# Head and first-phase schedule: layer-0 query preparation for the later batches, the low-part stacking DMAs for batch 1, and the slots of the shared preparation bank

A Trainium2 kernel in raw Bass, reviewed for correctness before it was run.

## The reference

~~~python
import numpy as np
import jax
import jax.numpy as jnp
def _softmax(x, axis=-1):
    return jax.nn.softmax(x, axis=axis)
def _gelu(x):
    return jax.nn.gelu(x, approximate=True)
def _silu(x):
    return jax.nn.silu(x)
def _sigmoid(x):
    return jax.nn.sigmoid(x)
def _layernorm(x, axis=-1, eps=1e-05):
    m = jnp.mean(x, axis=axis, keepdims=True)
    v = jnp.var(x, axis=axis, keepdims=True)
    return (x - m) / jnp.sqrt(v + eps)
def _scatter_add(tgt, idx, src, axis=0):
    return tgt.at[idx].add(src)
def _segment_sum(src, seg, n):
    return jax.ops.segment_sum(src, seg, n)
kernel_name = 'mk_xattn_ffn_d2_seqx_r8_c9b1b0'
def setup_inputs(seed: int=0):
    np.random.seed(seed)
    _w = jnp.asarray
    def _rec_inputs():
        import jax
        import jax.numpy as jnp
        _rk = jax.random.key(seed)
        x = 7.22e-05 + 1 * jax.random.normal(jax.random.fold_in(_rk, 1), (4, 512, 128), jnp.float32)
        _lenS = 512 - jax.random.randint(jax.random.fold_in(_rk, 7), (4,), 0, max(1, 512 // 4) + 1, jnp.int32)
        _lenS2 = 77 - jax.random.randint(jax.random.fold_in(_rk, 8), (4,), 0, max(1, 77 // 4) + 1, jnp.int32)
        _ctx_768P = jax.random.normal(jax.random.fold_in(_rk, 11), (4, 16, 96), jnp.float32)
        _ctx_768c = jax.random.dirichlet(jax.random.fold_in(_rk, 511), 0.3 * jnp.ones((16,), jnp.float32), (4, 77))
        _ctx_768t = jnp.einsum('bsk,bkd->bsd', _ctx_768c, _ctx_768P)
        _ctx_768t = _ctx_768t * jax.lax.rsqrt(jnp.mean(jnp.square(_ctx_768t)) + 1e-12) * 0.953939
        ctx_768 = -0.000191848 + 0.999787 * (_ctx_768t + 0.3 * jax.random.normal(jax.random.fold_in(_rk, 611), (4, 77, 96), jnp.float32))
        return (x, ctx_768)
    x, ctx_768 = _rec_inputs()
    def _L0_xattn_setup():
        import jax, jax.numpy as jnp
        import numpy as np
        NUM_HEADS = 16
        CLAMP = 10000.0
        key = jax.random.key(seed)
        ks = jax.random.split(key, 8)
        B, Nq, Nkv, Cq, Ckv = (4, 256, 256, 128, 96)
        s_q = 1.0 / np.sqrt(Cq)
        s_kv = 1.0 / np.sqrt(Ckv)
        return {'query': jax.random.normal(ks[0], (B, Nq, Cq), jnp.float32), 'key_value': jax.random.normal(ks[1], (B, Nkv, Ckv), jnp.float32), 'Wq': jax.random.normal(ks[2], (Cq, Cq), jnp.float32) * s_q, 'bq': jnp.zeros((Cq,), jnp.float32), 'Wk': jax.random.normal(ks[3], (Ckv, Cq), jnp.float32) * s_kv, 'bk': jnp.zeros((Cq,), jnp.float32), 'Wv': jax.random.normal(ks[4], (Ckv, Cq), jnp.float32) * s_kv, 'bv': jnp.zeros((Cq,), jnp.float32), 'Wo': jax.random.normal(ks[5], (Cq, Cq), jnp.float32) * s_q, 'bo': jnp.zeros((Cq,), jnp.float32)}
    _L0_xattn_all = _L0_xattn_setup()
    _L0_xattn_in = {k: v for k, v in _L0_xattn_all.items() if k in ('Wq', 'bq', 'Wk', 'bk', 'Wv', 'bv', 'Wo', 'bo')}
    del _L0_xattn_all
    def _L0_ffn_setup():
        import jax, jax.numpy as jnp
        import numpy as np
        D_MODEL = 128
        EXPERT_DIM = 64
        N_EXPERTS = 8
        TOP_K = 2
        def _sq_relu(h):
            return jnp.square(jax.nn.relu(h))
        key = jax.random.key(seed)
        ks = jax.random.split(key, 6)
        s = 0.02
        x = jax.random.normal(ks[0], (2, 256, D_MODEL), dtype=jnp.float32)
        Ws1 = jax.random.normal(ks[1], (D_MODEL, EXPERT_DIM), dtype=jnp.float32) * s
        Ws2 = jax.random.normal(ks[2], (EXPERT_DIM, D_MODEL), dtype=jnp.float32) * s
        W1 = jax.random.normal(ks[3], (N_EXPERTS, D_MODEL, EXPERT_DIM), dtype=jnp.float32) * s
        W2 = jax.random.normal(ks[4], (N_EXPERTS, EXPERT_DIM, D_MODEL), dtype=jnp.float32) * s
        Wr = jax.random.normal(ks[5], (D_MODEL, N_EXPERTS), dtype=jnp.float32) * s
        return {'x': x, 'Ws1': Ws1, 'Ws2': Ws2, 'W1': W1, 'W2': W2, 'Wr': Wr}
    _L0_ffn_all = _L0_ffn_setup()
    _L0_ffn_in = {k: v for k, v in _L0_ffn_all.items() if k in ('Ws1', 'Ws2', 'W1', 'W2', 'Wr')}
    del _L0_ffn_all
    def _L1_xattn_setup():
        import jax, jax.numpy as jnp
        import numpy as np
        B, LQ, LK = (4, 256, 256)
        D1, D2, H = (128, 96, 128)
        key = jax.random.key(seed)
        ks = jax.random.split(key, 9)
        s1, s2, sh = (1.0 / np.sqrt(D1), 1.0 / np.sqrt(D2), 1.0 / np.sqrt(H))
        return {'query': jax.random.normal(ks[0], (B, LQ, D1), jnp.float32), 'key': jax.random.normal(ks[1], (B, LK, D2), jnp.float32), 'value': jax.random.normal(ks[2], (B, LK, D2), jnp.float32), 'Wq': jax.random.normal(ks[3], (D1, H), jnp.float32) * s1, 'bq': jax.random.normal(ks[4], (H,), jnp.float32) * s1, 'Wk': jax.random.normal(ks[5], (D2, H), jnp.float32) * s2, 'bk': jax.random.normal(ks[6], (H,), jnp.float32) * s2, 'Wv': jax.random.normal(ks[7], (D2, H), jnp.float32) * s2, 'bv': jax.random.normal(ks[8], (H,), jnp.float32) * s2}
    _L1_xattn_all = _L1_xattn_setup()
    _L1_xattn_in = {k: v for k, v in _L1_xattn_all.items() if k in ('Wq', 'bq', 'Wk', 'bk', 'Wv', 'bv')}
    del _L1_xattn_all
    def _L1_ffn_setup():
        import jax, jax.numpy as jnp
        import numpy as np
        CAPACITY_FACTOR = 1.0
        key = jax.random.key(seed)
        ks = jax.random.split(key, 5)
        B, S, D, E, F = (2, 256, 128, 8, 512)
        x = jax.random.normal(ks[0], (B, S, D), dtype=jnp.float32)
        Ws = jax.random.normal(ks[1], (D, E), dtype=jnp.float32) * (1.0 / np.sqrt(D))
        bs = jnp.zeros((E,), dtype=jnp.float32)
        W1 = jax.random.normal(ks[2], (E, D, F), dtype=jnp.float32) * (1.0 / np.sqrt(D))
        b1 = jnp.zeros((E, F), dtype=jnp.float32)
        W2 = jax.random.normal(ks[3], (E, F, D), dtype=jnp.float32) * (1.0 / np.sqrt(F))
        b2 = jnp.zeros((E, D), dtype=jnp.float32)
        return {'x': x, 'Ws': Ws, 'bs': bs, 'W1': W1, 'b1': b1, 'W2': W2, 'b2': b2}
    _L1_ffn_all = _L1_ffn_setup()
    _L1_ffn_in = {k: v for k, v in _L1_ffn_all.items() if k in ('Ws', 'bs', 'W1', 'b1', 'W2', 'b2')}
    del _L1_ffn_all
    return {'x': x, 'ctx_768': ctx_768, 'L0_xattn_Wq': _L0_xattn_in['Wq'], 'L0_xattn_bq': _L0_xattn_in['bq'], 'L0_xattn_Wk': _L0_xattn_in['Wk'], 'L0_xattn_bk': _L0_xattn_in['bk'], 'L0_xattn_Wv': _L0_xattn_in['Wv'], 'L0_xattn_bv': _L0_xattn_in['bv'], 'L0_xattn_Wo': _L0_xattn_in['Wo'], 'L0_xattn_bo': _L0_xattn_in['bo'], 'L0_ffn_Ws1': _L0_ffn_in['Ws1'], 'L0_ffn_Ws2': _L0_ffn_in['Ws2'], 'L0_ffn_W1': _L0_ffn_in['W1'], 'L0_ffn_W2': _L0_ffn_in['W2'], 'L0_ffn_Wr': _L0_ffn_in['Wr'], 'L1_xattn_Wq': _L1_xattn_in['Wq'], 'L1_xattn_bq': _L1_xattn_in['bq'], 'L1_xattn_Wk': _L1_xattn_in['Wk'], 'L1_xattn_bk': _L1_xattn_in['bk'], 'L1_xattn_Wv': _L1_xattn_in['Wv'], 'L1_xattn_bv': _L1_xattn_in['bv'], 'L1_ffn_Ws': _L1_ffn_in['Ws'], 'L1_ffn_bs': _L1_ffn_in['bs'], 'L1_ffn_W1': _L1_ffn_in['W1'], 'L1_ffn_b1': _L1_ffn_in['b1'], 'L1_ffn_W2': _L1_ffn_in['W2'], 'L1_ffn_b2': _L1_ffn_in['b2']}
def reference(x, ctx_768, L0_xattn_Wq, L0_xattn_bq, L0_xattn_Wk, L0_xattn_bk, L0_xattn_Wv, L0_xattn_bv, L0_xattn_Wo, L0_xattn_bo, L0_ffn_Ws1, L0_ffn_Ws2, L0_ffn_W1, L0_ffn_W2, L0_ffn_Wr, L1_xattn_Wq, L1_xattn_bq, L1_xattn_Wk, L1_xattn_bk, L1_xattn_Wv, L1_xattn_bv, L1_ffn_Ws, L1_ffn_bs, L1_ffn_W1, L1_ffn_b1, L1_ffn_W2, L1_ffn_b2):
    import jax
    import jax.numpy as jnp
    def _L0_xattn_ref(query, key_value, Wq, bq, Wk, bk, Wv, bv, Wo, bo):
        import jax, jax.numpy as jnp
        import numpy as np
        NUM_HEADS = 16
        CLAMP = 10000.0
        B, Nq, Cq = query.shape
        Nkv = key_value.shape[1]
        H = NUM_HEADS
        D = Cq // H
        scale = D ** (-0.5)
        q = (query @ Wq + bq).reshape(B, Nq, H, D).transpose(0, 2, 1, 3)
        k = (key_value @ Wk + bk).reshape(B, Nkv, H, D).transpose(0, 2, 1, 3)
        v = (key_value @ Wv + bv).reshape(B, Nkv, H, D).transpose(0, 2, 1, 3)
        attn = jnp.einsum('bhqd,bhkd->bhqk', q, k) * scale
        attn = jnp.clip(attn, -CLAMP, CLAMP)
        attn = jax.nn.softmax(attn, axis=-1)
        attn = jnp.where(jnp.any(jnp.isnan(attn)), jnp.asarray(1.0 / Nkv, attn.dtype), attn)
        x = jnp.einsum('bhqk,bhkd->bqhd', attn, v).reshape(B, Nq, Cq)
        return x @ Wo + bo
    def _L0_ffn_ref(x, Ws1, Ws2, W1, W2, Wr):
        import jax, jax.numpy as jnp
        import numpy as np
        D_MODEL = 128
        EXPERT_DIM = 64
        N_EXPERTS = 8
        TOP_K = 2
        def _sq_relu(h):
            return jnp.square(jax.nn.relu(h))
        shape = x.shape
        xf = x.reshape(-1, D_MODEL)
        out_shared = _sq_relu(xf @ Ws1) @ Ws2
        logits = xf @ Wr
        top_vals, top_idx = jax.lax.top_k(logits, TOP_K)
        rw = jax.nn.softmax(top_vals.astype(jnp.float32), axis=-1).astype(x.dtype)
        onehot = jax.nn.one_hot(top_idx, N_EXPERTS, dtype=x.dtype)
        prob = jnp.einsum('tk,tke->te', rw, onehot)
        prob = jnp.trunc(prob)
        h = _sq_relu(jnp.einsum('td,edf->tef', xf, W1))
        y = jnp.einsum('tef,efd->ted', h, W2)
        out_routed = jnp.einsum('ted,te->td', y, prob)
        return (out_shared + out_routed).reshape(shape)
    def _L1_xattn_ref(query, key, value, Wq, bq, Wk, bk, Wv, bv):
        import jax, jax.numpy as jnp
        import numpy as np
        B, LQ, LK = (4, 256, 256)
        D1, D2, H = (128, 96, 128)
        q = jnp.einsum('bqd,dh->bqh', query, Wq) + bq
        k = jnp.einsum('bkd,dh->bkh', key, Wk) + bk
        v = jnp.einsum('bkd,dh->bkh', value, Wv) + bv
        scores = jnp.einsum('bqh,bkh->bqk', q, k)
        weights = jax.nn.softmax(scores, axis=-1)
        return jnp.einsum('bqk,bkh->bqh', weights, v)
    def _L1_ffn_ref(x, Ws, bs, W1, b1, W2, b2):
        import jax, jax.numpy as jnp
        import numpy as np
        CAPACITY_FACTOR = 1.0
        B, S, D = x.shape
        E = Ws.shape[1]
        N = B * S
        k = int(CAPACITY_FACTOR * N / E)
        xf = x.reshape(N, D)
        route_prob = jax.nn.softmax(xf @ Ws + bs, axis=-1).T
        route_vals, routes = jax.lax.top_k(route_prob, k)
        xin = xf[routes]
        h = jax.nn.gelu(jnp.einsum('ekd,edf->ekf', xin, W1) + b1[:, None, :])
        out = jnp.einsum('ekf,efd->ekd', h, W2) + b2[:, None, :]
        out = out * route_vals[..., None]
        final = jnp.zeros((N, D), dtype=x.dtype).at[routes.reshape(-1)].add(out.reshape(-1, D))
        return final.reshape(B, S, D)
    x = x + _L0_xattn_ref(_layernorm(x, axis=-1), ctx_768, L0_xattn_Wq, L0_xattn_bq, L0_xattn_Wk, L0_xattn_bk, L0_xattn_Wv, L0_xattn_bv, L0_xattn_Wo, L0_xattn_bo)
    x = x + _L0_ffn_ref(_layernorm(x, axis=-1), L0_ffn_Ws1, L0_ffn_Ws2, L0_ffn_W1, L0_ffn_W2, L0_ffn_Wr)
    x = x + _L1_xattn_ref(_layernorm(x, axis=-1), ctx_768, ctx_768, L1_xattn_Wq, L1_xattn_bq, L1_xattn_Wk, L1_xattn_bk, L1_xattn_Wv, L1_xattn_bv)
    x = x + _L1_ffn_ref(_layernorm(x, axis=-1), L1_ffn_Ws, L1_ffn_bs, L1_ffn_W1, L1_ffn_b1, L1_ffn_W2, L1_ffn_b2)
    return x
_drawn_inputs = setup_inputs
def setup_inputs(seed=0):
    import zlib
    import numpy as np
    out = dict(_drawn_inputs(seed))
    spreads = {'L0_xattn_bq': (0.0, 0.1),
     'L0_xattn_bk': (0.0, 0.8),
     'L0_xattn_bv': (0.0, 0.1),
     'L0_xattn_bo': (0.0, 0.1),
     'L1_ffn_bs': (0.0, 0.328),
     'L1_ffn_b1': (0.0, 0.458),
     'L1_ffn_b2': (0.0, 0.301)}
    factors = {'L0_ffn_Ws1': 3.21, 'L0_ffn_Ws2': 3.133, 'L1_xattn_bk': 8.0}
    for name, (base, spread) in spreads.items():
        noise = np.random.default_rng([zlib.crc32(name.encode()), seed]).standard_normal(out[name].shape)
        drawn = base * np.exp(spread * noise) if base else spread * noise
        out[name] = jnp.asarray(drawn.astype(out[name].dtype))
    for name, factor in factors.items():
        out[name] = (out[name] * factor).astype(out[name].dtype)
    return out
~~~

## The kernel before

This version passed the check below.

Parts that the change does not touch are left out, as marked.

~~~python
from contextlib import ExitStack
import numpy as np
import concourse.bass as bass
from concourse import mybir
F32 = mybir.dt.float32
BF16 = mybir.dt.bfloat16
F16 = mybir.dt.float16
I32 = mybir.dt.int32
U16 = mybir.dt.uint16
ALU = mybir.AluOpType
ACT = mybir.ActivationFunctionType
X = mybir.AxisListType.X
P = 128
B, T, D = 4, 512, 128
J = T // P
NT = B * J
NK, DC = 77, 96
H = 16
HD = D // H
HK = H * NK
G = 4
GH = H // G
GK = GH * NK
GC = -(-GK // P)
CW = -(-GK // GC)
CH = G * GC
WINDOW = max(c * CW % NK for c in range(GC)) + CW
GD = GH * HD
E, F = 8, 512
FC = F // P
CAP = B * T // E
SH = CAP // P
F0 = 64
EPS = 1e-5
CLAMP = 1e4
PART_MAX = 256.0
ROW = D + E
BITS = 30
HEAD_GROUPS = ((0, 6), (6, 6), (12, 4))
FAST, SLOTS = 2, CH
GROUPS = ((0, 0, 1), (0, 1, 2)) + tuple((e, 0, SH) for e in range(1, E))
NG = len(GROUPS)
WARM = 10
INDEX_GROUPS = ((0, 1), (1, 4), (4, 8))
RK = P // E
LEVELS = 6
ACT_T = B // 2
def chunk_rows(c):
    return min(CW, GK - c * CW)
def index_group(e):
    return [g for g, (e0, e1) in enumerate(INDEX_GROUPS) if e0 <= e < e1][0]
def constants():
    r = np.arange(P)
    ident = np.eye(P, dtype=np.float32)
    head_mask = (r[:, None] // HD == np.arange(H)[None]).astype(np.float32)
    part_mask = (r[:, None] % GD // HD == np.arange(GH)[None]).astype(np.float32)
    rows = np.arange(GC)[None, :, None] * CW + r[:, None, None]
    own_head = (rows // NK == np.arange(GD)[None, None] // HD) & (r[:, None, None] < CW) & (rows < GK)
    value_mask = own_head.astype(np.float32).reshape(P, GC * GD)
    slot = np.stack([r + P * s for s in range(SH)], 1).astype(np.float32)
    c32 = np.concatenate([ident, head_mask, value_mask, slot], 1)
# ... lines 62 to 76 left out
    level = (r[:, None] % RK + 1).astype(np.float32)
    return {"c_f32": np.concatenate([c32, own, part_mask, level], 1).copy(), "c_bf16": c16, "c_neg": neg16, "c_rows": crow,
            "c_bits": np.ascontiguousarray(cbits)}
def program(nc, a, out):
    NSTEP = BITS // FAST
    K = 1 << FAST
    with ExitStack() as ctx:
        def sb(name, shape, dt=F32):
            return ctx.enter_context(nc.sbuf_tensor(name, shape, dt))
        def sem(name):
            return ctx.enter_context(nc.semaphore(name))
        gather_rows = nc.dram_tensor("gather_rows", (B * T, ROW), F32).ap()
        psum = ctx.enter_context(nc.psum_tensor("psum", [P, 8, 512], F32))
        bank = [psum[:, i, :] for i in range(8)]
        NV = GC * GD
# ... lines 92 to 124 left out
        v1 = sb("v1", [NK, B, D])
        w_k4 = sb("w_k4", [DC + 1, G, 4, GD])
        w_q4 = sb("w_q4", [P, G, 4, GD])
        b_q4 = sb("b_q4", [P, G])
        k_parts = sb("k_parts", [P, G, B, NK], F16)
        k_stack = sb("k_stack", [P, B, G, GH, NK], F16)
        q_hi = sb("q_hi", [P, 2, T], F16)
        q_lo = sb("q_lo", [P, 2, T], F16)
        q_stack = sb("q_stack", [P, B, G, T], F16)
        v8 = sb("v8", [P, B, GC, G, GD])
        mrow = sb("mrow", [P, 2, J, H], BF16)
        mT = sb("mT", [P, 2, T], BF16)
# ... lines 137 to 196 left out
        def logits(ps):
            return ps[:, 0:J * E].rearrange("p (j e) -> p j e", j=J)
        v_ps = prep_ps[0:CW, 0:GC * D]
        mT_ps = prep_ps[0:H, 0:256].bitcast(BF16)
# ... lines 201 to 206 left out
        ld_x = [sem(f"ld_x{b}") for b in range(B)]
        ld_ctx, ld_c32, ld_c16, ld_kv, ld_q, ld_bo = (sem(n) for n in ("ld_ctx", "ld_c32", "ld_c16", "ld_kv", "ld_q", "ld_bo"))
        ld_neg, ld_k, ld_q0, ld_bq = sem("ld_neg"), sem("ld_k"), sem("ld_q0"), sem("ld_bq")
        ld_ffn, ld_rt, ld_rc, ld_b1, ld_b2 = (sem(n) for n in ("ld_ffn", "ld_rt", "ld_rc", "ld_b1", "ld_b2"))
# ... lines 211 to 217 left out
        q4_ps_done, q4_hi_done, q4_lo_done, b_q4_done = (sem(n) for n in ("q4_ps_done", "q4_hi_done", "q4_lo_done", "b_q4_done"))
        q_hi_done, q_lo_done = sem("q_hi_done"), sem("q_lo_done")
        q_stack_done = [sem(f"q_stack_done{b}") for b in range(B)]
        v_ps_done, v8_done = sem("v_ps_done"), sem("v8_done")
        once_ps_done, once_done = sem("once_ps_done"), sem("once_done")
# ... lines 223 to 228 left out
        s_ps_done, max_done, mT_ps_done, mT_done = sem("s_ps_done"), sem("max_done"), sem("mT_ps_done"), sem("mT_done")
        st_ps_done, exp_done = sem("st_ps_done"), sem("exp_done")
        o_ps_done, attT_done = sem("o_ps_done"), sem("attT_done")
        wo_ps_done, res1_done, res0_done = sem("wo_ps_done"), sem("res1_done"), sem("res0_done")
        lg0_ps_done, top0_done, hid_ps_done, hid_done, hid2_done = (sem(n) for n in ("lg0_ps_done", "top0_done", "hid_ps_done", "hid_done", "hid2_done"))
        ffn_ps_done, res2_done = sem("ffn_ps_done"), sem("res2_done")
        q1_ps_done, q1_done, s1_ps_done, sub1_done, exp1_done = (sem(n) for n in ("q1_ps_done", "q1_done", "s1_ps_done", "sub1_done", "exp1_done"))
        p1T_ps_done, p1T_done, o1_ps_done, res3_done, r1_done = (sem(n) for n in ("p1T_ps_done", "p1T_done", "o1_ps_done", "res3_done", "r1_done"))
        lg1_ps_done, sub2_done, exp2_done, prob_done = sem("lg1_ps_done"), sem("sub2_done"), sem("exp2_done"), sem("prob_done")
        ge_done, cnt_ps_done = sem("ge_done"), sem("cnt_ps_done")
        rep_done, spread_ps_done, spread_done, mark_done, act_count_done = (
            sem(n) for n in ("rep_done", "spread_ps_done", "spread_done", "mark_done", "act_count_done"))
        probT_ps_done, part_ps_done, chosenT_done = sem("probT_ps_done"), sem("part_ps_done"), sem("chosenT_done")
        chosen_done, chosenT_ps_done, pre_done, base_ps_done, cumx_done, idx_ps_done, idx_done = (
            sem(n) for n in ("chosen_done", "chosenT_ps_done", "pre_done", "base_ps_done", "cumx_done", "idx_ps_done", "idx_done"))
        xinT_ps_done, xinT_done, h_ps_done, gelu_done, y_ps_done, y_done = (
            sem(n) for n in ("xinT_ps_done", "xinT_done", "h_ps_done", "gelu_done", "y_ps_done", "y_done"))
        half_set, own_base_done, onehot_done = sem("half_set"), sem("own_base_done"), sem("onehot_done")
        suspect_done, flag_ps_done, flag_done, turn = sem("suspect_done"), sem("flag_ps_done"), sem("flag_done"), sem("turn")
        eq_done, rank_ps_done, ld_g = sem("eq_done"), sem("rank_ps_done"), sem("ld_g")
        dve_chain, pool_chain = sem("dve_chain"), sem("pool_chain")
        UNITS = B + 1
        halves = ((0, J // 2, (bank[2], bank[3]), bank[5]), (J // 2, J, (bank[0], bank[1]), bank[7]))
        def units(t):
            return [(t, 0, J, tail1_ps, tail2_ps)] if t < B - 1 else [(t + k, *half) for k, half in enumerate(halves)]
        def layer1_slot(t, s):
            if t == B - 2 and s >= 7:
                return s + 3
            return s if t < B - 1 else s - 2
        def router1_slot(t, s):
            return s + 3 if t == B - 2 else s
        def spread_slot(t):
            return 6 if t < B - 2 else SLOTS - 1
        def last_unit(t):
            return t + len(units(t))
        def tokens(dram, b):
            return dram[b].rearrange("(p j) d -> p j d", j=J)
        PREFIX = (("fetch", 4), ("rstd0", 2), ("norm0", 1), ("turn0", 1), ("turned0", 1), ("query", 1), ("queried", 1), ("score", 3))
        NAN = PREFIX + (("nan", 6),)
        TILE = PREFIX + (
            ("clip", 6), ("exp", 1), ("weigh", 4), ("weights_T", CH), ("weights_copy", GC), ("attend", CH), ("attended", 4),
            ("att_T", 1), ("att_copy", 1), ("project", 1), ("add_att", 3), ("rstd1", 2), ("norm1", 1), ("turn1", 1), ("turned1", 1),
            ("route", 1), ("top", 3), ("route_exp", 1), ("route_weights", 4))
        for n in range(E + 1):
            TILE += ((f"up{n}", 1), (f"relu{n}", 1), (f"square{n}", 1), (f"down{n}", 1), (f"add{n}", 1))
        TILE += (
            ("stats2", 2), ("rstd2", 2), ("norm2", 1), ("turn2", 1), ("turned2", 1), ("query1", 1), ("queried1", 1), ("score1", 1),
            ("shift1", 3), ("exp1", 1), ("weigh1", 3), ("weights1_T", 1), ("weights1_copy", 1), ("attend1", 1), ("add_att1", 3),
            ("rstd3", 2), ("norm3", 1), ("turn3", 1), ("turned3", 1), ("route1", 1), ("shift2", 3), ("exp2", 1), ("share", 8),
            ("store", 32))
        LOADS = 32
        NAN_N, TILE_N = sum(n for _, n in NAN), sum(n for _, n in TILE)
        AFTER_NAN = LOADS + NT * NAN_N
        FLAGGED = 5
        TURNS_ALL = AFTER_NAN + FLAGGED + NT * TILE_N
        class Turns:
            def __init__(self, eng, stages, name, at):
                self.eng, self.at, self.k = eng, at + sum(n for _, n in stages[:[m for m, _ in stages].index(name)]), 0
            def __call__(self, held=True):
                self.eng.wait_ge(turn, self.at + self.k)
                if not held and self.eng is nc.vector:
                    self.eng.memset(idle[:, 0:1], 0.0)
                if not held and self.eng is nc.gpsimd:
                    self.eng.tensor_tensor(idle[:, 1:2], half_neg[:, 0:1], half_neg[:, 0:1], ALU.add)
                self.k += 1
            def end(self, ins):
                ins.then_inc(turn, 1)
# ... lines 296 to 383 left out
        def run_tile(eng, i):
            at = AFTER_NAN + FLAGGED + i * TILE_N
            prefix_stages(eng, TILE, at, i)
            def stage(name):
                return Turns(eng, TILE, name, at)
            if eng is nc.vector:
                heads = spans["w"][:, 0:HK].rearrange("p (h k) -> p h k", h=H)
# ... lines 391 to 456 left out
            if eng is nc.tensor:
# ... lines 458 to 464 left out
                for g in range(G):
                    for c in range(GC):
                        n, o = chunk_rows(c), c * D + g * GD
                        go(); go.end(eng.matmul(bank[0][:, g * GD:(g + 1) * GD], wT[0:n, c, g, :], spans["v8"][0:n, o:o + GD],
                                                start=(c == 0), stop=(c == GC - 1)))
                def turned(name, b, src, rows=P):
# ... lines 471 to 509 left out
            if eng is nc.sync:
                go = stage("store")
                go()
                eng.dma_start(out.rearrange("b (p j) d -> p b j d", j=J)[:, bass.ds(i // J, 1), bass.ds(i % J, 1), :],
                              spans["x"].rearrange("p (a b d) -> p a b d", a=1, b=1)).then_inc(turn, 16)
                eng.dma_start(gather_rows.rearrange("(b p j) n -> p b j n", b=B, j=J)[:, bass.ds(i // J, 1), bass.ds(i % J, 1), :],
                              spans["row"].rearrange("p (a b d) -> p a b d", a=1, b=1)).then_inc(turn, 16)
        block = ctx.enter_context(nc.Block())
        @block.sync
        def _(sp):
            sp.dma_start(x[:, 0:J, :], tokens(a["x"], 0)).then_inc(ld_x[0], 16)
            sp.dma_start(w_q[:, 0, :], a["L0_xattn_Wq"]).then_inc(ld_q0, 16)
            sp.dma_start(x[:, J:2 * J, :], tokens(a["x"], 1)).then_inc(ld_x[1], 16)
            sp.dma_start(c16[:].bitcast(U16), a["c_bf16"]).then_inc(ld_c16, 16)
            sp.wait_ge(consts_set, 2)
            sp.dma_start(neg_head[0:H, :].bitcast(U16), a["c_neg"]).then_inc(ld_neg, 16)
            for b in range(2, B):
                sp.dma_start(x[:, b * J:(b + 1) * J, :], tokens(a["x"], b)).then_inc(ld_x[b], 16)
            for n, w in ((1, "L1_xattn_Wq"), (2, "L0_xattn_Wo")):
                sp.dma_start(w_q[:, n, :], a[w]).then_inc(ld_q, 16)
            sp.dma_start(b_q[:, 1:2], a["L1_xattn_bq"].rearrange("(d o) -> d o", o=1)).then_inc(ld_q, 16)
            sp.dma_start(bo_rows[:], a["L0_xattn_bo"].rearrange("(o d) -> o d", o=1).broadcast_to([P, D])).then_inc(ld_bo, 16)
            sp.dma_start(w_s1[:], a["L0_ffn_Ws1"]).then_inc(ld_ffn, 16)
            sp.dma_start(w_s2[:], a["L0_ffn_Ws2"]).then_inc(ld_ffn, 16)
            sp.dma_start(w_r[:, 0, :], a["L0_ffn_Wr"]).then_inc(ld_rt, 16)
            sp.dma_start(w_r[:, 1, :], a["L1_ffn_Ws"]).then_inc(ld_rt, 16)
            sp.dma_start(bs_rows[:], a["L1_ffn_bs"].rearrange("(o d) -> o d", o=1).broadcast_to([P, E])).then_inc(ld_rt, 16)
            sp.dma_start(tile_rows[:], a["c_rows"]).then_inc(ld_rc, 16)
            sp.dma_start(bit_steps[:], a["c_bits"]).then_inc(ld_rc, 16)
            sp.dma_start(b1_rows[:], a["L1_ffn_b1"].rearrange("e (c p) -> (e c) p", p=P)).then_inc(ld_b1, 16)
            sp.dma_start(b2_rows[:], a["L1_ffn_b2"].rearrange("(o e) d -> o e d", o=1).broadcast_to([P, E, D])).then_inc(ld_b2, 16)
            def stack_queries(b):
                for r, (part, split) in enumerate(((q_hi, q_hi_done), (q_hi, q_hi_done), (q_lo, q_lo_done), (q_lo, q_lo_done))):
                    if r % 2 == 0:
                        sp.wait_ge(split, b)
                    for g in range(G):
                        sp.dma_start(q_stack[r * GD:(r + 1) * GD, b, g, :],
                                     part[g * GD:(g + 1) * GD, b % 2, :]).then_inc(q_stack_done[b], 16)
            stack_queries(1)
            for ph in range(B + 3):
                if ph + 2 < B:
                    stack_queries(ph + 2)
                if ph == B - 1:
                    for e in range(E):
                        sp.dma_start(w1[:, e, :], a["L1_ffn_W1"][e]).then_inc(ld_w[e], 16)
                        sp.dma_start(w2[:, e, :, :], a["L1_ffn_W2"][e].rearrange("(c p) d -> p c d", p=P)).then_inc(ld_w[e], 16)
                b = ph - 3
                if 0 <= b:
                    sp.wait_ge(prob_done, last_unit(b))
                    sp.dma_start(gather_rows[b * T:(b + 1) * T, :].rearrange("(p j) n -> p j n", j=J),
                                 xrow[:, b % 2, :, :]).then_inc(rows_out[b], 16)
                b = ph - 2
                if 0 <= b < B:
                    sp.wait_ge(res3_done, last_unit(b))
                    sp.dma_start(tokens(out, b), res[:, b * J:(b + 1) * J, :]).then_inc(out_base, 16)
            sp.wait_ge(out_base, 16 * B)
            sp.wait_ge(flag_done, 1)
            with sp.If(sp.value_load(flag[0:1, 0:1], min_val=0, max_val=1) > 0):
                start_general(sp)
                with sp.Fori(0, NT) as i:
                    run_tile(sp, i)
                sp.wait_ge(turn, TURNS_ALL)
            sp.wait_ge(out_add, 16 * SH * E)
        @block.scalar
        def _(act):
            act.dma_start(ctx_in[:], a["ctx_768"].rearrange("b k c -> k b c")).then_inc(ld_ctx, 16)
            act.dma_start(c32[:], a["c_f32"]).then_inc(ld_c32, 16)
            act.dma_start(w_kv[0:DC, 0, :], a["L0_xattn_Wk"]).then_inc(ld_k, 16)
            act.dma_start(w_kv[DC:DC + 1, 0, :], a["L0_xattn_bk"].rearrange("(o d) -> o d", o=1)).then_inc(ld_k, 16)
            act.dma_start(b_q[:, 0:1], a["L0_xattn_bq"].rearrange("(d o) -> d o", o=1)).then_inc(ld_bq, 16)
            def copy_T(n, u, ps, j0=0, j1=J):
                cols = slice(j0 * P, j1 * P)
                act.wait_ge(xnT_ps_done[n], u + 1)
                nc.scalar.copy(xnT[:, n, cols], ps[:, cols]).then_inc(xnT_done[n], 1)
            act.wait_ge(ctxT_ps_done, 1)
            act.wait_ge(consts_set, 1)
            for o in range(0, WINDOW, NK):
                n = min(NK, WINDOW - o)
                ins = nc.scalar.copy(ctxT[0:DC, :, o:o + n],
                                     tail1_ps[1][0:DC, 0:B * NK].rearrange("p (b k) -> p b k", b=B)[:, :, 0:n])
            ins.then_inc(ctxT_done, 1)
            copy_T(0, 0, prep_ps)
            for u in range(2):
                act.wait_ge(k4_ps_done, u + 1)
                nc.scalar.activation(k_parts[:, 2 * u:2 * u + 2].rearrange("p g b k -> p g (b k)"), k4_ps[:, 2 * u:2 * u + 2, :], ACT.Copy,
                                     scale=float(HD) ** -0.5).then_inc(k_hi_done, 1)
            act.wait_ge(b_q4_done, 1)
            for u in range(2):
                act.wait_ge(q4_ps_done, u + 1)
                for g in (2 * u, 2 * u + 1):
                    ins = nc.scalar.activation(q_stack[:, 0, g, :], q4_ps[:, g, :], ACT.Identity, bias=b_q4[:, g:g + 1])
                ins.then_inc(q4_hi_done, 1)
            def q_high(b):
                act.wait_ge(q_ps_done, b)
                if b >= 3:
                    act.wait_ge(q_stack_done[b - 2], 256)
                nc.scalar.activation(q_hi[:, b % 2, :], prep_ps[:, :], ACT.Identity, bias=b_q[:, 0:1]).then_inc(q_hi_done, 1)
            copy_T(0, 1, prep_ps)
            q_high(1)
            for ph in range(B + 3):
                b = ph
                for s in range(SLOTS):
                    if b < B:
                        act.wait_ge(st_ps_done, b * CH + s + 1)
                        if b >= 2 and s == 0:
                            act.wait_ge(o_ps_done, b - 1)
                        n = chunk_rows(s // G)
                        nc.scalar.activation(pT[0:n, b % 2, s, :], ST_ps[s % 2][0:n, :], ACT.Exp).then_inc(exp_done, 1)
                    if b + 2 < B and s == 1:
                        copy_T(0, b + 2, prep_ps)
                    if b + 2 < B and s == 2:
                        q_high(b + 2)
                    if b == 0 and s == 3:
                        act.wait_ge(once_ps_done, 1)
                        nc.scalar.copy(k1T[:].rearrange("p b k -> p (b k)"), tail2_ps[:, 0:B * NK]).then_inc(once_done, 1)
                    if b == 0 and s == 5:
                        act.wait_ge(once_ps_done, 2)
                        nc.scalar.copy(v1[:].rearrange("p b k -> p (b k)"), tail2_ps[0:NK, :]).then_inc(once_done, 1)
                    if b == 0 and s == 7:
                        act.wait_ge(once_ps_done, 3)
                        nc.scalar.activation(kT[:].rearrange("p b k -> p (b k)"), tail2_ps[:, 0:B * NK], ACT.Copy,
                                             scale=float(HD) ** -0.5).then_inc(once_done, 1)
                    if b == 0 and s == 9:
                        act.wait_ge(once_ps_done, 4)
                        nc.scalar.copy(b1[:], tail2_ps[:, 0:E * FC]).then_inc(once_done, 1)
                    t = ph - 1
                    for u, j0, j1, ps, _ in units(t) if 0 <= t < B else ():
                        cols = slice(j0 * P, j1 * P)
                        if s == 8:
                            copy_T(1, u, ps[0], j0, j1)
                        if s == 9:
                            act.wait_ge(hid_ps_done, u + 1)
                            nc.scalar.activation(hid[:, cols], ps[1][0:F0, cols], ACT.Relu).then_inc(hid_done, 1)
                            act.wait_ge(hid_done, u + 1)
                            nc.scalar.activation(hid2[:, cols], hid[:, cols], ACT.Square).then_inc(hid2_done, 1)
                    t = ph - 2
                    for u, j0, j1, _, ps in units(t) if 0 <= t < B else ():
                        cols = slice(j0 * P, j1 * P)
                        if s == layer1_slot(t, 2):
                            copy_T(2, u, ps, j0, j1)
                        if s == layer1_slot(t, 3):
                            act.wait_ge(q1_ps_done, u + 1)
                            nc.scalar.activation(q1T[:, cols], ps[:, cols], ACT.Identity, bias=b_q[:, 1:2]).then_inc(q1_done, 1)
                        if s == layer1_slot(t, 5):
# ... lines 654 to 707 left out
        def _(pe):
# ... lines 709 to 738 left out
            def scores(b, j, groups=range(G)):
                if j == 0 and groups[0] == 0:
                    if b >= 1:
                        pe.wait_ge(q_stack_done[b], 256)
                    if b == 0:
                        pe.wait_ge(k_lo_done, 2)
                        warm_head(10)
                    pe.wait_ge(k_stack_done, b + 1)
                for g in groups:
# ... lines 748 to 750 left out
                    if u >= 2:
                        if b == 0:
                            warm_head(1)
                        pe.wait_ge(max_done, u - 1)
                    pe.matmul(S_ps[u % 2][:, 0:GK], q_stack[:, b, g, j * P:(j + 1) * P],
                              k_stack[:, b, g].rearrange("p h k -> p (h k)"), start=True, stop=True).then_inc(s_ps_done, 1)
            def maxima_T(b, j):
                pe.wait_ge(max_done, G * (b * J + j + 1))
                if j == 0:
                    if b == 0:
                        pe.wait_ge(q_lo_done, 1)
                    pe.wait_ge(v8_done, b)
                ins = pe.transpose(mT_ps[:, j * P:(j + 1) * P], mrow[:, b % 2, j, :], ident16)
# ... lines 764 to 770 left out
            def scores_T(b, s):
# ... lines 772 to 776 left out
                n, o = chunk_rows(c), c * CW
                pe.matmul(ST_ps[s % 2][0:n, :], k_stack[:, b, g].rearrange("p h k -> p (h k)")[:, o:o + n], q_stack[:, b, g, :],
                          start=True, stop=False)
                pe.matmul(ST_ps[s % 2][0:n, :], neg_head[:, g * GK + o:g * GK + o + n], mT[:, b % 2, :], start=False,
                          stop=True).then_inc(st_ps_done, 1)
            def attend(b, c):
# ... lines 783 to 790 left out
                for to, of in ((O_ps, None), (den_ps, value_mask)):
                    for g in range(G):
                        lhsT = v8[0:n, b, c, g, :] if of is None else of[0:n, c, :]
                        ins = pe.matmul(to[g * GD:(g + 1) * GD, :], lhsT, pT[0:n, b % 2, c * G + g, :], start=(c == 0),
                                        stop=(c == GC - 1), tile_position=(0, g * GD))
                if c == GC - 1:
                    ins.then_inc(o_ps_done, 1)
# ... lines 798 to 814 left out
            for g in range(G):
                ins = pe.matmul(k4_ps[:, g, :], w_k4[:, g].rearrange("p r d -> p (r d)"), ctxT[:, :, 0:NK], start=True, stop=True)
                if g % 2:
                    ins.then_inc(k4_ps_done, 1)
            pe.wait_ge(xnT_done[0], 1)
            pe.wait_ge(w_4_done, 2)
            for g in range(G):
                ins = pe.matmul(q4_ps[:, g, :], w_q4[:, g].rearrange("p r d -> p (r d)"), xnT[:, 0, :], start=True, stop=True)
                if g % 2:
                    ins.then_inc(q4_ps_done, 1)
            for j in range(J):
                scores(0, j)
                if j == 0:
                    prep_T(1)
                if j == 1:
                    prep_q(1)
                if j == 2:
                    pe.wait_ge(ld_c16, 16)
                if j >= 2:
                    maxima_T(0, j - 2)
            maxima_T(0, J - 2)
            pe.wait_ge(ld_neg, 16)
            warm_head(3)
            for ph in range(B + 3):
                b = ph
                for s in range(SLOTS):
                    t = ph - 1
                    if b < B and s == 0:
                        maxima_T(b, J - 1)
                    if 0 <= t < B and s < GC - 1:
                        attend(t, s + 1)
                    if b < B:
                        scores_T(b, s)
                        if b + 2 < B and s == 1:
                            prep_T(b + 2)
                        if b + 2 < B and s == 2:
                            prep_q(b + 2)
                        if b + 1 < B:
                            if b == 1 and s == 4:
                                pe.wait_ge(once_done, 4)
                                warm(8, 4)
                            if s >= 4:
                                scores(b + 1, (s - 4) // 2, range((s % 2) * 2, (s % 2) * 2 + 2))
                            if s in (6, 8, 10):
                                maxima_T(b + 1, s // 2 - 3)
                        if s == 3:
                            if b + 2 < B:
                                warm(4, 0)
                            pe.wait_ge(q_lo_done, min(b + 2, B - 1))
                            if b == 0:
                                pe.wait_ge(ld_kv, 96)
                            values(b)
                    if b == 0 and s == 3:
                        pe.matmul(tail2_ps[:, 0:B * NK], w_kv[:, 2, :], ctxT[:, :, 0:NK], start=True, stop=True).then_inc(once_ps_done, 1)
                    if b == 0 and s == 5:
                        pe.wait_ge(once_done, 1)
                        for c in range(B):
                            ins = pe.matmul(tail2_ps[0:NK, c * D:(c + 1) * D], ctxT[:, c, 0:NK], w_kv[:, 3, :], start=True, stop=True)
                        ins.then_inc(once_ps_done, 1)
                    if b == 0 and s == 7:
                        pe.wait_ge(once_done, 2)
                        pe.matmul(tail2_ps[:, 0:B * NK], w_kv[:, 0, :], ctxT[:, :, 0:NK], start=True, stop=True).then_inc(once_ps_done, 1)
                    if b == 0 and s == 9:
                        pe.wait_ge(once_done, 3)
                        pe.wait_ge(ld_b1, 16)
                        pe.transpose(tail2_ps[:, 0:E * FC], b1_rows[:], ident[0:E * FC, 0:E * FC]).then_inc(once_ps_done, 1)
                    for u, j0, j1, ps, _ in units(t) if 0 <= t < B else ():
                        cols = slice(j0 * P, j1 * P)
                        if s == 5:
                            pe.wait_ge(attT_done, u + 1)
                            if t == 0:
                                pe.wait_ge(ld_q, 48)
                            for j in range(j0, j1):
                                ins = pe.matmul(ps[1][:, j * P:(j + 1) * P], attT[:, j * P:(j + 1) * P], w_q[:, 2, :],
                                                start=True, stop=True)
                            ins.then_inc(wo_ps_done, 1)
                        if s == 8:
                            if ph == B - 1:
                                warm(10, 1)
                            if t == B - 1:
                                if j0 > 0:
                                    pe.wait_ge(spread_done, 1)
                                warm(14 if j0 == 0 else 3, 2 if j0 == 0 else 0)
                            pe.wait_ge(xn_done[1], u + 1)
# ... lines 899 to 1074 left out
        def _(dve):
# ... lines 1076 to 1093 left out
            def rtiles(b):
                return res[:, b * J:(b + 1) * J, :]
            def add_attention1(t):
                for u, j0, j1, _, ps in units(t):
# ... lines 1098 to 1105 left out
            def ln3_apply(t):
                if t >= 2:
                    dve.wait_ge(rows_out[t - 2], 16)
                for u, j0, j1, _, _ in units(t):
                    ln_apply(3, u, rtiles(t), xrow[:, t % 2, :, 0:D], j0, j1)
            def ln0_stats(b):
                dve.wait_ge(ld_x[b], 16)
                ln_stats(0, x[:, b * J:(b + 1) * J, :])
            def ln0_apply(b):
                src = x[:, b * J:(b + 1) * J, :]
                if b >= 1:
                    dve.wait_ge(xnT_ps_done[0], b)
                ln_apply(0, b, src, xn[:, 0])
            def q_low(b):
                dve.wait_ge(q_hi_done, b)
                if b >= 3:
                    dve.wait_ge(q_stack_done[b - 2], 256)
                dve.scalar_tensor_tensor(q_lo[:, b % 2, :], prep_ps[:, :], b_q[:, 0:1], q_hi[:, b % 2, :], ALU.add,
                                         ALU.subtract).then_inc(q_lo_done, 1)
            def maxima(b, j, groups=range(G)):
                for g in groups:
                    u = (b * J + j) * G + g
# ... lines 1128 to 1135 left out
            def values_out(b):
                dve.wait_ge(v_ps_done, b + 1)
                for c in range(GC):
                    ins = dve.tensor_tensor(v8[0:CW, b, c], v_ps[:, c * D:(c + 1) * D].rearrange("p (g d) -> p g d", g=G),
                                            value_mask[0:CW, c, :].unsqueeze(1).broadcast_to([CW, G, GD]), ALU.mult)
                ins.then_inc(v8_done, 1)
            def normalise(b):
                dve.wait_ge(o_ps_done, b + 1)
                for _, j0, j1, _, _ in units(b):
                    cols = slice(j0 * P, j1 * P)
                    settle(dve.reciprocal(rden[:, cols], den_ps[:, cols]))
                    dve.tensor_tensor(attT[:, cols], O_ps[:, cols], rden[:, cols], ALU.mult).then_inc(attT_done, 1)
            with nc.allow_low_precision("a shift of the exponent that numerator and denominator share"):
                dve.memset(half_neg[:], -0.5).then_inc(half_set, 1)
                dve.memset(ctxT[DC:DC + 1, :, :], 1.0).then_inc(consts_set, 1)
                dve.memset(mT[:], 0.0)
                dve.memset(neg_head[:], 0.0).then_inc(consts_set, 1)
                ln0_stats(0)
                dve.wait_ge(ld_k, 32)
                dve.tensor_copy(w_k4[:], w_kv[:, 0, :].rearrange("p (g d) -> p g d", g=G).unsqueeze(2).broadcast_to([DC + 1, G, 4, GD])
                                ).then_inc(w_4_done, 1)
                ln0_apply(0)
                dve.wait_ge(ld_q0, 16)
                dve.tensor_copy(w_q4[:], w_q[:, 0, :].rearrange("p (g d) -> p g d", g=G).unsqueeze(2).broadcast_to([P, G, 4, GD])
                                ).then_inc(w_4_done, 1)
                ln0_stats(1)
                dve.wait_ge(ld_bq, 16)
                for g in range(G):
                    for r in range(4):
                        ins = dve.tensor_copy(b_q4[r * GD:(r + 1) * GD, g:g + 1], b_q[g * GD:(g + 1) * GD, 0:1])
                ins.then_inc(b_q4_done, 1)
                ln0_apply(1)
                for u in range(2):
                    dve.wait_ge(k_hi_done, u + 1)
                    for r in (1, 3):
                        part = k_parts[r * GD:(r + 1) * GD, 2 * u:2 * u + 2].rearrange("p g b k -> p g (b k)")
                        ins = dve.scalar_tensor_tensor(part, k4_ps[r * GD:(r + 1) * GD, 2 * u:2 * u + 2, :], float(HD) ** -0.5, part,
                                                       ALU.mult, ALU.subtract)
                    ins.then_inc(k_lo_done, 1)
                for u in range(2):
                    dve.wait_ge(q4_hi_done, u + 1)
                    for g in (2 * u, 2 * u + 1):
                        part = q_stack[2 * GD:, 0, g, :]
                        ins = dve.scalar_tensor_tensor(part, q4_ps[2 * GD:, g, :], b_q4[2 * GD:, g:g + 1], part, ALU.add, ALU.subtract)
                    ins.then_inc(q4_lo_done, 1)
                dve.wait_ge(ld_c32, 16)
                dve.memset(low, 0.0)
                dve.tensor_scalar(mark[:, 0:1], level, 1.0 / RK, None, ALU.mult).then_inc(mark_done, 1)
                maxima(0, 0)
                ln0_stats(2)
                maxima(0, 1)
                q_low(1)
                maxima(0, 2)
                ln0_apply(2)
                maxima(0, 3)
                for ph in range(B + 3):
                    b = ph
                    for s in range(SLOTS):
                        if b < B and s == 0:
                            maxima_out(b)
                        if b + 1 < B and s >= 4:
                            maxima(b + 1, (s - 4) // 2, range((s % 2) * 2, (s % 2) * 2 + 2))
                        if b + 2 < B and s == 2:
                            q_low(b + 2)
                        if b < B and s == 4:
                            values_out(b)
                        if b + 3 < B and s == 3:
                            ln0_stats(b + 3)
                        if b + 3 < B and s == 10:
                            ln0_apply(b + 3)
                        t = ph - 2
                        for u, j0, j1, _, _ in units(t) if 0 <= t < B and s == 0 else ():
                            ln_apply(2, u, rtiles(t), xn[:, 2], j0, j1)
                        if ph == B + 1 and s == 0:
                            add_attention1(B - 2)
                            ln3_apply(B - 2)
                        t = ph - 3
                        for u, j0, j1, _, ps in units(t) if 0 <= t < B else ():
                            js = slice(j0, j1)
                            l, m = lg[:, t % 2, js], lm[:, t % 2, js]
                            m_rows = m.unsqueeze(2).broadcast_to([P, j1 - j0, E])
                            if s == router1_slot(t, 1):
                                dve.wait_ge(lg1_ps_done, u + 1)
                                settle(dve.tensor_tensor(l, logits(ps)[:, js], bs_rows[:].unsqueeze(1).broadcast_to([P, j1 - j0, E]), ALU.add))
                                settle(dve.tensor_reduce(m, l, X, ALU.max))
                                dve.tensor_tensor(l, l, m_rows, ALU.subtract).then_inc(sub2_done, 1)
                            if s == router1_slot(t, 3):
                                dve.wait_ge(exp2_done, u + 1)
                                settle(dve.tensor_reduce(m, l, X, ALU.add))
                                settle(dve.reciprocal(m, m))
                                if t == B - 1:
                                    dve.wait_ge(spread_ps_done, B - 1)
                                    shape = [P, j1 - j0, E, RK]
                                    dve.tensor_tensor(rep_rows[:, js], l.unsqueeze(3).broadcast_to(shape),
                                                      m.unsqueeze(2).unsqueeze(3).broadcast_to(shape), ALU.mult).then_inc(rep_done, 1)
                                dve.tensor_tensor(xrow[:, t % 2, js, D:ROW], l, m_rows, ALU.mult).then_inc(prob_done, 1)
                                dve.wait_ge(prob_done, u + 1)
                                dve.tensor_copy(prob[:, :, t * J + j0:t * J + j1].rearrange("p e j -> p j e"),
# ... lines 1234 to 1415 left out
        def _(pool):
# ... lines 1417 to 1448 left out
            for n, (w, bias) in enumerate((("L0_xattn_Wv", "L0_xattn_bv"), ("L1_xattn_Wk", "L1_xattn_bk"), ("L1_xattn_Wv", "L1_xattn_bv"))):
                pool.dma_start(w_kv[0:DC, n + 1, :], a[w]).then_inc(ld_kv, 16)
                pool.dma_start(w_kv[DC:DC + 1, n + 1, :], a[bias].rearrange("(o d) -> o d", o=1)).then_inc(ld_kv, 16)
            ln_rstd(0, 2)
            stack_keys(1)
# ... lines 1454 to 1513 left out
_INS = ["x", "ctx_768", "L0_xattn_Wq", "L0_xattn_bq", "L0_xattn_Wk", "L0_xattn_bk", "L0_xattn_Wv", "L0_xattn_bv",
# ... lines 1515 to 1517 left out
def kernel(**inputs):
# ... lines 1519 to 1522 left out
    for name, v in [(n, np.ascontiguousarray(inputs[n])) for n in _INS] + list(constants().items()):
        arrays[f"in_{name}"] = v
        args[name] = nc.dram_tensor(f"in_{name}", v.shape, mybir.dt.from_np(v.dtype), kind="ExternalInput").ap()
    out = nc.dram_tensor("out_0", (B, T, D), F32, kind="ExternalOutput").ap()
    program(nc, args, out)
    r = run_bass_kernel_spmd(nc, [arrays], core_ids=[0])
    return r.results[0]["out_0"]
~~~

## The change

The change shortens the start of the pipeline. The eight DMAs that stack the low query parts of batch 1 move from the sync queue to the ACT queue, so the sync queue no longer stalls on `q_low(1)`. VectorE takes the third score maxima before `q_low(1)`, and batch 2's layer norm is split, with its statistics earlier and its application after `maxima_out(0)`. In phase 0 the chain `prep_T`, `prep_q`, `q_low`, `values`, `values_out` then runs one slot later, through `prep_slot`, while later phases keep their slots.

~~~diff
--- before.py
+++ after.py
@@ -258,8 +258,10 @@
         def router1_slot(t, s):
             return s + 3 if t == B - 2 else s
         def spread_slot(t):
             return 6 if t < B - 2 else SLOTS - 1
+        def prep_slot(b):
+            return 2 if b == 0 else 1
         def last_unit(t):
             return t + len(units(t))
         def tokens(dram, b):
             return dram[b].rearrange("(p j) d -> p j d", j=J)
@@ -539,8 +541,10 @@
             sp.dma_start(b1_rows[:], a["L1_ffn_b1"].rearrange("e (c p) -> (e c) p", p=P)).then_inc(ld_b1, 16)
             sp.dma_start(b2_rows[:], a["L1_ffn_b2"].rearrange("(o e) d -> o e d", o=1).broadcast_to([P, E, D])).then_inc(ld_b2, 16)
             def stack_queries(b):
                 for r, (part, split) in enumerate(((q_hi, q_hi_done), (q_hi, q_hi_done), (q_lo, q_lo_done), (q_lo, q_lo_done))):
+                    if b == 1 and r >= 2:
+                        continue
                     if r % 2 == 0:
                         sp.wait_ge(split, b)
                     for g in range(G):
                         sp.dma_start(q_stack[r * GD:(r + 1) * GD, b, g, :],
@@ -605,8 +609,12 @@
                     act.wait_ge(q_stack_done[b - 2], 256)
                 nc.scalar.activation(q_hi[:, b % 2, :], prep_ps[:, :], ACT.Identity, bias=b_q[:, 0:1]).then_inc(q_hi_done, 1)
             copy_T(0, 1, prep_ps)
             q_high(1)
+            act.wait_ge(q_lo_done, 1)
+            for r in (2, 3):
+                for g in range(G):
+                    act.dma_start(q_stack[r * GD:(r + 1) * GD, 1, g, :], q_lo[g * GD:(g + 1) * GD, 1, :]).then_inc(q_stack_done[1], 16)
             for ph in range(B + 3):
                 b = ph
                 for s in range(SLOTS):
                     if b < B:
@@ -614,11 +622,11 @@
                         if b >= 2 and s == 0:
                             act.wait_ge(o_ps_done, b - 1)
                         n = chunk_rows(s // G)
                         nc.scalar.activation(pT[0:n, b % 2, s, :], ST_ps[s % 2][0:n, :], ACT.Exp).then_inc(exp_done, 1)
-                    if b + 2 < B and s == 1:
+                    if b + 2 < B and s == prep_slot(b):
                         copy_T(0, b + 2, prep_ps)
-                    if b + 2 < B and s == 2:
+                    if b + 2 < B and s == prep_slot(b) + 1:
                         q_high(b + 2)
                     if b == 0 and s == 3:
                         act.wait_ge(once_ps_done, 1)
                         nc.scalar.copy(k1T[:].rearrange("p b k -> p (b k)"), tail2_ps[:, 0:B * NK]).then_inc(once_done, 1)
@@ -844,11 +852,11 @@
                     if 0 <= t < B and s < GC - 1:
                         attend(t, s + 1)
                     if b < B:
                         scores_T(b, s)
-                        if b + 2 < B and s == 1:
+                        if b + 2 < B and s == prep_slot(b):
                             prep_T(b + 2)
-                        if b + 2 < B and s == 2:
+                        if b + 2 < B and s == prep_slot(b) + 1:
                             prep_q(b + 2)
                         if b + 1 < B:
                             if b == 1 and s == 4:
                                 pe.wait_ge(once_done, 4)
@@ -856,14 +864,14 @@
                             if s >= 4:
                                 scores(b + 1, (s - 4) // 2, range((s % 2) * 2, (s % 2) * 2 + 2))
                             if s in (6, 8, 10):
                                 maxima_T(b + 1, s // 2 - 3)
-                        if s == 3:
+                        if b == 0 and s == 3:
+                            pe.wait_ge(ld_kv, 96)
+                        if s == prep_slot(b) + 2:
                             if b + 2 < B:
                                 warm(4, 0)
                             pe.wait_ge(q_lo_done, min(b + 2, B - 1))
-                            if b == 0:
-                                pe.wait_ge(ld_kv, 96)
                             values(b)
                     if b == 0 and s == 3:
                         pe.matmul(tail2_ps[:, 0:B * NK], w_kv[:, 2, :], ctxT[:, :, 0:NK], start=True, stop=True).then_inc(once_ps_done, 1)
                     if b == 0 and s == 5:
@@ -1171,8 +1179,9 @@
                         part = k_parts[r * GD:(r + 1) * GD, 2 * u:2 * u + 2].rearrange("p g b k -> p g (b k)")
                         ins = dve.scalar_tensor_tensor(part, k4_ps[r * GD:(r + 1) * GD, 2 * u:2 * u + 2, :], float(HD) ** -0.5, part,
                                                        ALU.mult, ALU.subtract)
                     ins.then_inc(k_lo_done, 1)
+                ln0_stats(2)
                 for u in range(2):
                     dve.wait_ge(q4_hi_done, u + 1)
                     for g in (2 * u, 2 * u + 1):
                         part = q_stack[2 * GD:, 0, g, :]
@@ -1181,24 +1190,24 @@
                 dve.wait_ge(ld_c32, 16)
                 dve.memset(low, 0.0)
                 dve.tensor_scalar(mark[:, 0:1], level, 1.0 / RK, None, ALU.mult).then_inc(mark_done, 1)
                 maxima(0, 0)
-                ln0_stats(2)
                 maxima(0, 1)
+                maxima(0, 2)
                 q_low(1)
-                maxima(0, 2)
-                ln0_apply(2)
                 maxima(0, 3)
                 for ph in range(B + 3):
                     b = ph
                     for s in range(SLOTS):
                         if b < B and s == 0:
                             maxima_out(b)
+                            if b == 0:
+                                ln0_apply(2)
                         if b + 1 < B and s >= 4:
                             maxima(b + 1, (s - 4) // 2, range((s % 2) * 2, (s % 2) * 2 + 2))
-                        if b + 2 < B and s == 2:
+                        if b + 2 < B and s == prep_slot(b) + 1:
                             q_low(b + 2)
-                        if b < B and s == 4:
+                        if b < B and s == prep_slot(b) + 3:
                             values_out(b)
                         if b + 3 < B and s == 3:
                             ln0_stats(b + 3)
                         if b + 3 < B and s == 10:
~~~

## The check

The check is the build for the chip, then a run in the instruction-level simulator with its race detector on. The run must end, and the outputs must be finite and agree with the reference within bounds. The ways it can end:

A. it passes
B. a data race: two accesses to the same memory (SBUF, PSUM or DRAM) that nothing orders, a PSUM bank conflict among them
C. a semaphore race: a wait that different increments can meet, or an increment or clear that is not ordered with a wait and can change what the wait sees
D. deadlock or hang: instructions wait on each other for ever, whether the build finds the cycle, the simulator stops, or the run times out
E. NaN or inf turns up in an output or on the way
F. wrong values: finite, but they differ from the reference by more than the check allows
G. a read of memory that was never written or still holds another tile's data, or an access out of bounds
H. the build refuses the kernel: no space, an operand or instruction that the hardware rules do not allow, or a check of the builder such as low-precision accumulation
I. the chip stops the program with an error

## The review, before the run

**PSUM bank of the warm-up matmuls (least trust).** In phase 0 the block `if s == prep_slot(b) + 2` moves from s = 3 to s = 4. It holds `warm(4, 0)` as well as `values(b)`. The body of `warm` is not shown, but its calls suggest that the second argument is a bank index.
- For the last tile, `warm(14 if j0 == 0 else 3, 2 if j0 == 0 else 0)` matches the halves `(bank[2], bank[3])` and `(bank[0], bank[1])`. It warms the bank that is about to be filled.
- `warm(8, 4)` follows `pe.wait_ge(once_done, 4)`, which would free `tail2_ps`.

Which buffer is bank 0? The old version ran `warm(4, 0)` at s = 3 of phases 0 and 1 with no wait in front.
- `ST_ps[0]` is then still being read by the exp of slot 2.
- `prep_ps` is still being read by `q_low`.
- `O_ps` and `den_ps` may be under `normalise` in phase 1.
- The score pair `S_ps` is idle: `maxima_T(b, J - 1)` at s = 0 waited for every maximum, and the next `scores` starts at s = 4.

So bank 0 is almost certainly one of the `S_ps` pair, most likely `S_ps[0]`.

At b = 0, s = 4, PE now issues these in order:
1. `scores_T(0, 4)`.
2. `scores(1, 0, range(0, 2))`, with u = 16 into `S_ps[0]` and u = 17 into `S_ps[1]`.
3. `warm(4, 0)`.
4. The wait on `q_lo_done`, then `values(0)`.

VectorE reads u = 16 in `maxima(1, 0, ...)` after `s_ps_done`. The visible protection of that read is `pe.wait_ge(max_done, u - 1)` before u = 18, one slot later. No shown wait puts the warm matmuls behind the read. They can overwrite the scores, or at least share the bank with a VectorE read. The Trainium skill's PSUM page says that accesses by two engines to one bank and quadrant must be kept apart, even at different columns. Phase 1 keeps s = 3, so the hazard is new and only in phase 0.

**`q_stack_done[1]`.** SP adds 8 × 16 and ACT adds 8 × 16, which makes 256. The waits in `scores`, `q_high(3)` and `q_low(3)` all ask for the full 256. Safe.

**ACT's DMA source.** `act.wait_ge(q_lo_done, 1)` precedes the reads of `q_lo[:, 1]`. `q_low(3)` waits for 256 before overwriting them. Safe.

**Deadlock in the head.**
- `maxima(0, 2)` needs u = 8..11, and PE issues all of `scores(0, 2)` before `maxima_T(0, 0)` waits on `q_lo_done`.
- u = 11 needs `max_done` 10, which VectorE reaches.
- `q_low(1)` needs `q_high(1)`, which ACT issues before its new wait.
- No cycle.

**Layer norm of batch 2.** `ln0_stats(2)` still follows `ln0_apply(1)`. `ln0_apply(2)` waits for `xnT_ps_done[0]` ≥ 2, met by `prep_T(1)`. It precedes `ln0_stats(3)` at s = 3 and `prep_T(2)` at s = 2. Safe.

**`prep_ps` chain in phase 0.**
- PE: `prep_T` at s = 2, `prep_q` at 3, `values` at 4. ACT: `copy_T` at 2, `q_high` at 3. VectorE: `q_low` at 3, `values_out` at 5.
- `maxima_T(1, 0)` at s = 6 waits for `v8_done` ≥ 1. VectorE reaches `values_out(0)` after u = 18 and 19, which PE issues at s = 5.
- Ordered and live.

**Weights for slot 3.** `pe.wait_ge(ld_kv, 96)` stays at s = 3, ahead of the `w_kv[:, 2, :]` matmul. Safe.

**Numerics, shapes and build.** The arithmetic, shapes and dtypes are the same. The new DMAs copy the same F16 slices as before, from a queue that already issues loads.

Chances: A 21%, B 67%, C 2%, D 4%, E 1%, F 4%, G 0.5%, H 0.5%, I 0%.

Forecast: B.

## The result

The version failed with a data race.

~~~text
PsumBankConflict: PSUM bank conflict (core 0): DVE READ(psum) and the earlier PE WRITE(psum) both use PSUM bank 0, partitions 0-31, and nothing orders them: the earlier instruction is PE instruction #90 and engine DVE is only synchronized with PE instructions through #85. Two engines may not access one 2048-byte PSUM bank within the same 32-partition quadrant at the same time, reads included and whether or not their bytes overlap (here partitions 0-127 on PE and 0-127 on DVE): the bank is one single-ported RAM per partition and the hardware does not arbitrate. On trn2 the NEFF runs to completion and NRT reports TRAINIUM_NC_ERROR_TYPE_PSUM_COLLISION (NRT_EXEC_COMPLETED_WITH_ERR, code 1004), a colliding read can return corrupted data and a colliding Activation or DVE write is mostly dropped; measured for every pairing of a PE write, an Activation read or write and a DVE read or write in one block, clean across quadrants and across banks. Order the two with a semaphore wait, or put them on different banks. (neuron-cc's scheduler fences such pairs, in a pass concourse does not run; Tile serializes the accesses to each PSUM bank.)
Prior Instruction I-974 :  PE Matmult out=[dt.float32@psum_set:[[4096, 128], [1, 512]]] in=[dt.bfloat16@c16_set:[[896, 128], [1, 512]], dt.bfloat16@c16_set:[[896, 128], [1, 128]]] start_tensor_calc=True stop_tensor_calc=True tile_size=(128, 128) tile_position=(0, 0) 
Current Instruction I-2878 : DVE TensorReduce wait:S[s_ps_done]>=17 out=[dt.bfloat16@mrow_set+64:[[128, 128], [1, 4]]] in=[dt.float32@psum_set:[[4096, 128], [77, 4], [1, 77]]] op=AluOpType.max axis=AxisListType.X  update:S[max_done]++1
~~~

## The repair

A later version passed the same check. Against the failing version:

~~~diff
--- before.py
+++ after.py
@@ -862,19 +862,19 @@
                                 pe.wait_ge(once_done, 4)
                                 warm(8, 4)
                             if s >= 4:
                                 scores(b + 1, (s - 4) // 2, range((s % 2) * 2, (s % 2) * 2 + 2))
                             if s in (6, 8, 10):
                                 maxima_T(b + 1, s // 2 - 3)
                         if b == 0 and s == 3:
                             pe.wait_ge(ld_kv, 96)
                         if s == prep_slot(b) + 2:
-                            if b + 2 < B:
+                            if 0 < b < B - 2:
                                 warm(4, 0)
                             pe.wait_ge(q_lo_done, min(b + 2, B - 1))
                             values(b)
                     if b == 0 and s == 3:
                         pe.matmul(tail2_ps[:, 0:B * NK], w_kv[:, 2, :], ctxT[:, :, 0:NK], start=True, stop=True).then_inc(once_ps_done, 1)
                     if b == 0 and s == 5:
                         pe.wait_ge(once_done, 1)
                         for c in range(B):
                             ins = pe.matmul(tail2_ps[0:NK, c * D:(c + 1) * D], ctxT[:, c, 0:NK], w_kv[:, 3, :], start=True, stop=True)
~~~

## Why

**The fault.** Two lines of the change produce it together. `prep_slot(0)` returns 2, and the block is now guarded by `if s == prep_slot(b) + 2:`, so in phase 0 it runs at s = 4 instead of s = 3. That block holds `warm(4, 0)` as well as `values(b)`. In the PE loop, s = 4 is also the first slot that issues scores for the next batch, and `scores(...)` stands before the block.

In phase 0 at s = 4, PE therefore issues `scores(1, 0, range(0, 2))` and then `warm(4, 0)`. With b = 1 and j = 0, the scores are u = (1·4 + 0)·4 + g, that is 16 and 17. They go to `S_ps[0]` and `S_ps[1]`.

**What should have protected the bank.** VectorE reads u = 16 in `maxima(1, 0, ...)`. The earliest protection shown for that read is `pe.wait_ge(max_done, u - 1)` in `scores`.
- For u = 17 it waits for `max_done` 16, which covers u = 0 to 15 only.
- For u = 18 it waits for 17, which covers u = 16, but u = 18 is issued at s = 5, after the warm matmuls.

The wait on `q_lo_done` after `warm` gives no order either. In VectorE's program `q_low(2)` stands at s = 3, before the maxima of u = 16.

**How the message fits.**
- The DVE instruction waits for `S[s_ps_done]>=17`, which the matmul of u = 16 supplies. It writes `mrow_set+64`, the start of the odd-batch half of `mrow` (J·H = 64). It reads four rows of 77 at the start of PSUM, so `S_ps[0]` is bank 0.
- The PE instruction reads bf16 from `c16_set` and writes 512 columns on 128 partitions of the same bank. It is not a score matmul, which reads `q_stack` and `k_stack`.
- If PE #85 is the matmul of u = 16, then u = 17 is #86 and the four warm matmuls are #87 to #90. The tool names #90 and says DVE is synchronized through #85.

In the old version the warm matmuls stood at s = 3. `maxima_T(b, J - 1)` at s = 0 had by then waited for all 16 maxima of batch 0, and no new score was in flight.

**The repair.** `if 0 < b < B - 2:` replaces `if b + 2 < B:`. With B = 4 the old condition holds for b = 0 and 1, the new one for b = 1 only. The four matmuls of phase 0 disappear, and with them the unordered write.

Phase 1 keeps its warm matmuls at s = 3. There `maxima_T(1, J - 1)` at s = 0 has waited for `max_done` 32, and u = 32 comes at s = 4. This is a cure: no access is hidden from the checker, the access is gone.

The rest of the change is unaltered in the version that passed, so it passes the check once the phase 0 warm matmuls are gone. That covers the ACT-queue DMAs with their `q_lo_done` wait, the moved `ln0_stats(2)` and `ln0_apply(2)`, the order of `maxima` and `q_low(1)`, and the shifted `prep_slot` chain itself.

**Not settled.** The body of `warm` is left out, so its second argument as bank index rests on the tool text. What the lost warm matmuls cost in time is not shown. Issuing them at s = 3 in phase 0 while `values(0)` stays at s = 4 would also keep them ahead of u = 16, but that combination was not run.

## On a chip

Yes, where the two accesses overlap in time. The Trainium skill's PSUM page says that a TensorE write and a VectorE read that overlap in one bank and quadrant raise `PSUM_COLLISION`, end the run with status 1004 and can return wrong data. Independently of the collision, the warm matmuls can overwrite the scores of u = 16 before their maxima are taken; the code's low-precision note names a shift of the exponent that numerator and denominator share, which fits these maxima, and how far the output would move is not shown.

## The review in hindsight

The review was right, and it named the exact pair. The deciding step was to look at everything inside the moved block: "It holds `warm(4, 0)` as well as `values(b)`." It then listed PE's order at s = 4 and saw that the warm matmuls now come after u = 16.

It also checked the existing guard with a number. `pe.wait_ge(max_done, u - 1)` covers the read of u = 16 only from u = 18 on, "one slot later". The tool's wait on `s_ps_done` 17 and the gap from #85 to #90 agree with this.

The identity of bank 0 was reached by elimination, from which buffers the old version could have warmed safely at s = 3. The review marked it as likely rather than shown, and the tool text confirmed it as `S_ps[0]`. There is no real flaw to name.

## What to carry to other kernels

When a block moves to another slot of a software pipeline, list every instruction in it, filler included, and find for each PSUM bank it writes who is still reading there at the new place. A matmul whose result nobody uses must still be kept apart from other engines' reads and writes of the bank and quadrants it writes. A position that was safe only because the bank was idle carries no semaphore with it, so the safety can be lost when the block passes the next producer. Check the existing waits by their counts: a wait that guards the next real write does not guard a filler write issued before it.
